# Final combine stage: the second partial-sum table is added by accumulating DMAs on the GpSimd queue instead of a separate load and a VectorE add

A Trainium2 kernel in raw Bass, reviewed for correctness before it was run.

## The reference

~~~python
import numpy as np
import jax
import jax.numpy as jnp
def _softmax(x, axis=-1):
    return jax.nn.softmax(x, axis=axis)
def _gelu(x):
    return jax.nn.gelu(x, approximate=True)
def _silu(x):
    return jax.nn.silu(x)
def _sigmoid(x):
    return jax.nn.sigmoid(x)
def _layernorm(x, axis=-1, eps=1e-05):
    m = jnp.mean(x, axis=axis, keepdims=True)
    v = jnp.var(x, axis=axis, keepdims=True)
    return (x - m) / jnp.sqrt(v + eps)
def _scatter_add(tgt, idx, src, axis=0):
    return tgt.at[idx].add(src)
def _segment_sum(src, seg, n):
    return jax.ops.segment_sum(src, seg, n)
kernel_name = 'mk_gps_d1_gnn_r8_b361db'
def setup_inputs(seed: int=0):
    np.random.seed(seed)
    _w = jnp.asarray
    def _rec_inputs():
        import jax
        import jax.numpy as jnp
        _gk = jax.random.key(seed)
        x = -0.0003713 + 1 * jax.random.normal(jax.random.fold_in(_gk, 1), (6250, 256), jnp.float32)
        src = jax.random.randint(jax.random.fold_in(_gk, 2), (100000,), 0, 6250, jnp.int32)
        dst = jax.random.randint(jax.random.fold_in(_gk, 3), (100000,), 0, 6250, jnp.int32)
        _o = jnp.argsort(dst, stable=True)
        src = src[_o]
        dst = dst[_o]
        edge_weight = -7.32377e-05 + 0.176746 * jax.random.normal(jax.random.fold_in(_gk, 12), (100000,), jnp.float32)
        return (x, src, dst, edge_weight)
    x, src, dst, edge_weight = _rec_inputs()
    def _L0_gnn_setup():
        import jax, jax.numpy as jnp
        import numpy as np
        N_NODES = 6250
        NNZ = 200000
        D_FEAT = 256
        key = jax.random.key(seed)
        k_x, k_v, k_r, k_c = jax.random.split(key, 4)
        x = jax.random.normal(k_x, (N_NODES, D_FEAT), dtype=jnp.float32)
        std = 1.0 / np.sqrt(NNZ / N_NODES)
        values = jax.random.normal(k_v, (NNZ,), dtype=jnp.float32) * std
        row = jax.random.randint(k_r, (NNZ,), 0, N_NODES, dtype=jnp.int64)
        col = jax.random.randint(k_c, (NNZ,), 0, N_NODES, dtype=jnp.int64)
        return {'x': x, 'values': values, 'row': row, 'col': col}
    _L0_gnn_all = _L0_gnn_setup()
    _L0_gnn_in = {k: v for k, v in _L0_gnn_all.items() if k in ()}
    del _L0_gnn_all
    def _L0_mix_setup():
        import jax, jax.numpy as jnp
        import numpy as np
        A, Bc, Cc = (0.5, 1.0, 1.0)
        H = 8
        EPS = 1e-12
        def _normalize(t):
            n = jnp.linalg.norm(t, axis=-1, keepdims=True)
            return t / jnp.maximum(n, EPS)
        key = jax.random.key(seed)
        ks = jax.random.split(key, 5)
        B, N, C = (8, 256, 256)
        D = C // H
        x = jax.random.normal(ks[0], (B, N, C), dtype=jnp.float32)
        Wqkv = jax.random.normal(ks[1], (3 * H * D, C), dtype=jnp.float32) * 0.02
        bqkv = jnp.zeros((3 * H * D,), dtype=jnp.float32)
        Wproj = jax.random.normal(ks[2], (C, H * D), dtype=jnp.float32) * 0.02
        bproj = jnp.zeros((C,), dtype=jnp.float32)
        temperature = jnp.ones((1, H, 1, 1), dtype=jnp.float32)
        return {'x': x, 'Wqkv': Wqkv, 'bqkv': bqkv, 'Wproj': Wproj, 'bproj': bproj, 'temperature': temperature}
    _L0_mix_all = _L0_mix_setup()
    _L0_mix_in = {k: v for k, v in _L0_mix_all.items() if k in ('Wqkv', 'bqkv', 'Wproj', 'bproj', 'temperature')}
    del _L0_mix_all
    def _L0_ffn_setup():
        import jax, jax.numpy as jnp
        import numpy as np
        B, S, H, F, E, K = (8, 512, 256, 512, 16, 2)
        EPS = 1e-05
        key = jax.random.key(seed)
        ks = jax.random.split(key, 9)
        sc = 0.02
        return {'x': jax.random.normal(ks[0], (B, S, H), dtype=jnp.float32), 'gate_w': jax.random.normal(ks[1], (H, E), dtype=jnp.float32) * sc, 'gate_b': jnp.zeros((E,), dtype=jnp.float32), 'w1': jax.random.normal(ks[2], (E, H, F), dtype=jnp.float32) * sc, 'b1': jnp.zeros((E, F), dtype=jnp.float32), 'w2': jax.random.normal(ks[3], (E, F, H), dtype=jnp.float32) * sc, 'b2': jnp.zeros((E, H), dtype=jnp.float32), 'gamma': jnp.ones((H,), dtype=jnp.float32), 'beta': jnp.zeros((H,), dtype=jnp.float32)}
    _L0_ffn_all = _L0_ffn_setup()
    _L0_ffn_in = {k: v for k, v in _L0_ffn_all.items() if k in ('gate_w', 'gate_b', 'w1', 'b1', 'w2', 'b2', 'gamma', 'beta')}
    del _L0_ffn_all
    return {'x': x, 'src': src, 'dst': dst, 'edge_weight': edge_weight, 'L0_mix_Wqkv': _L0_mix_in['Wqkv'], 'L0_mix_bqkv': _L0_mix_in['bqkv'], 'L0_mix_Wproj': _L0_mix_in['Wproj'], 'L0_mix_bproj': _L0_mix_in['bproj'], 'L0_mix_temperature': _L0_mix_in['temperature'], 'L0_ffn_gate_w': _L0_ffn_in['gate_w'], 'L0_ffn_gate_b': _L0_ffn_in['gate_b'], 'L0_ffn_w1': _L0_ffn_in['w1'], 'L0_ffn_b1': _L0_ffn_in['b1'], 'L0_ffn_w2': _L0_ffn_in['w2'], 'L0_ffn_b2': _L0_ffn_in['b2'], 'L0_ffn_gamma': _L0_ffn_in['gamma'], 'L0_ffn_beta': _L0_ffn_in['beta']}
def reference(x, src, dst, edge_weight, L0_mix_Wqkv, L0_mix_bqkv, L0_mix_Wproj, L0_mix_bproj, L0_mix_temperature, L0_ffn_gate_w, L0_ffn_gate_b, L0_ffn_w1, L0_ffn_b1, L0_ffn_w2, L0_ffn_b2, L0_ffn_gamma, L0_ffn_beta):
    import jax
    import jax.numpy as jnp
    def _L0_gnn_ref(x, values, row, col):
        import jax, jax.numpy as jnp
        import numpy as np
        N_NODES = 6250
        NNZ = 200000
        D_FEAT = 256
        msgs = values[:, None] * x[col]
        out = jax.ops.segment_sum(msgs, row, num_segments=N_NODES)
        return out
    def _L0_mix_ref(x, Wqkv, bqkv, Wproj, bproj, temperature):
        import jax, jax.numpy as jnp
        import numpy as np
        A, Bc, Cc = (0.5, 1.0, 1.0)
        H = 8
        EPS = 1e-12
        def _normalize(t):
            n = jnp.linalg.norm(t, axis=-1, keepdims=True)
            return t / jnp.maximum(n, EPS)
        B, N, C = x.shape
        D = C // H
        scale = float(D) ** 0.25
        qkv = (x @ Wqkv.T + bqkv).reshape(B, N, 3, H, D)
        qkv = jnp.transpose(qkv, (2, 0, 3, 1, 4))
        q, k, v = (qkv[0], qkv[1], qkv[2])
        q = q * scale
        v1 = jnp.concatenate([jnp.ones((B, H, N, 1), dtype=v.dtype), v], axis=-1)
        qn = _normalize(q) * (scale * temperature)
        kn = _normalize(k) * scale
        vN = v1 / N
        kv_mod = jnp.einsum('bhni,bhnj,bhne->bhije', kn, kn, vN)
        kv = jnp.einsum('bhnd,bhne->bhde', kn, vN)
        vsum = jnp.sum(vN, axis=-2)[:, :, None, :]
        y = A * jnp.einsum('bhni,bhnj,bhije->bhne', qn, qn, kv_mod) + scale ** 2 * Bc * jnp.einsum('bhnd,bhde->bhne', qn, kv) + scale ** 4 * Cc * vsum
        y_norm, y = (y[..., :1], y[..., 1:])
        y = y / y_norm
        out = jnp.transpose(y, (0, 2, 1, 3)).reshape(B, N, H * D)
        return out @ Wproj.T + bproj
    def _L0_ffn_ref(x, gate_w, gate_b, w1, b1, w2, b2, gamma, beta):
        import jax, jax.numpy as jnp
        import numpy as np
        B, S, H, F, E, K = (8, 512, 256, 512, 16, 2)
        EPS = 1e-05
        gate_logits = x @ gate_w + gate_b
        topk_vals, topk_idx = jax.lax.top_k(gate_logits, K)
        topk_w = jax.nn.softmax(topk_vals, axis=-1)
        h = jax.nn.relu(jnp.einsum('bsh,ehf->bsef', x, w1) + b1)
        expert_out = jnp.einsum('bsef,efh->bseh', h, w2) + b2
        sel = jnp.take_along_axis(expert_out, topk_idx[:, :, :, None], axis=2)
        moe = jnp.sum(topk_w[..., None] * sel, axis=2)
        y = x + moe
        mu = jnp.mean(y, axis=-1, keepdims=True)
        var = jnp.var(y, axis=-1, keepdims=True)
        return (y - mu) / jnp.sqrt(var + EPS) * gamma + beta
    xn = _layernorm(x, axis=-1)
    x = x + _L0_gnn_ref(xn, edge_weight, src, dst) + _L0_mix_ref(xn[None], L0_mix_Wqkv, L0_mix_bqkv, L0_mix_Wproj, L0_mix_bproj, L0_mix_temperature)[0]
    x = x + _L0_ffn_ref(_layernorm(x, axis=-1)[None], L0_ffn_gate_w, L0_ffn_gate_b, L0_ffn_w1, L0_ffn_b1, L0_ffn_w2, L0_ffn_b2, L0_ffn_gamma, L0_ffn_beta)[0]
    return x
_drawn_inputs = setup_inputs
def setup_inputs(seed=0):
    import zlib
    import numpy as np
    out = dict(_drawn_inputs(seed))
    spreads = {'L0_mix_bqkv': (0.0, 0.311),
     'L0_mix_bproj': (0.0, 0.1),
     'L0_mix_temperature': (1.0, 0.6),
     'L0_ffn_gate_b': (0.0, 0.1),
     'L0_ffn_b1': (0.0, 0.787),
     'L0_ffn_b2': (0.0, 0.1),
     'L0_ffn_gamma': (1.0, 0.2),
     'L0_ffn_beta': (0.0, 0.1)}
    factors = {'L0_mix_Wqkv': 27.416}
    for name, (base, spread) in spreads.items():
        noise = np.random.default_rng([zlib.crc32(name.encode()), seed]).standard_normal(out[name].shape)
        drawn = base * np.exp(spread * noise) if base else spread * noise
        out[name] = jnp.asarray(drawn.astype(out[name].dtype))
    for name, factor in factors.items():
        out[name] = (out[name] * factor).astype(out[name].dtype)
    return out
~~~

## The kernel before

This version passed the check below.

Parts that the change does not touch are left out, as marked.

~~~python
from contextlib import ExitStack
import concourse.bass as bass
from concourse import mybir
ALU = mybir.AluOpType
ACT = mybir.ActivationFunctionType
AX = mybir.AxisListType
F32 = mybir.dt.float32
I32 = mybir.dt.int32
BF16 = mybir.dt.bfloat16
U32 = mybir.dt.uint32
P = 128
N = 6250
E = 100000
C = 256
H, D = 8, 32
X = 16
F = 512
FC = F // P
NT = 50
NP = NT * P
EB = 8
GB = 12
NBK = 49
CT = 16
NCH = 49
ET = NCH * CT
assert ET * P >= E and NBK * P >= N
NB = 104
NRB = NB * EB // 64
assert NRB * 64 == NB * EB
DUMMY = 1024 * P
SPREAD = (N - P) // (P - 1)
assert SPREAD * (P - 1) + P - 1 < N
CW = CT * P + P
WID = NBK * CT
TG = 112
NTG = WID // TG
assert TG * NTG == WID and TG % CT == 0
BEND = [7, 14, 21, 28, 35, 42, 47, 49]
OHA = 6
CAP = (ET + 4) * P
LW = DUMMY + NBK * CAP
ROWS = 1 << 16
assert (DUMMY + NBK * CAP) // P < ROWS and NBK * ROWS + ROWS < 1 << 24 and DUMMY // P >= 2 * (NB * EB // 2) + 128
BIG = 16384
DW = 48
NK = NBK
QB = 4
NQB = (NK + QB - 1) // QB
SKIP = 3
KE = 4
KP = (NK - SKIP) * KE
EP = 416
assert EP % 2 == 0 and 2 * EP <= NB * EB and 2 * EP * P >= E + NBK * (P - 1)
TILES = -(-E // P)
OCTS, QUADS, PAIRED = (-(-(TILES - k * NBK) // (k + 1)) * (k + 1) // 2 for k in (7, 3, 1))
assert OCTS % 4 == 0 and (QUADS - OCTS) % 2 == 0
FINS = (4, 2, 2, 2)
QP = KP + sum(FINS)
PERS = (9, 9)
ENT = 4 * NBK
SCALE = float(D) ** 0.25
EPS_N = 1e-12
EPS_LN = 1e-5
U = 5
NU = NT // U
R = NP + P
ZW = C + 4
FT = 113
FTL = FT + 4
assert FT >= (2 * NK * P + X * (P - 1)) // P and FT % 4 == 1
ZR = X * R + 20 * P
def unit_tiles(u):
    return min(U, NK - u * U)
def width(b):
# ... lines 76 to 85 left out
GAPS = 7
# ... lines 87 to 101 left out
ORDER = pair_order()
PAIRS = len(ORDER)
def unit_edges(e):
    n = 4 if e < OCTS else 2 if e < QUADS else 1
    first = e - (e - (0 if e < OCTS else OCTS)) % n
    return range(first, first + n)
def sums(what, i):
    if what == "proj":
        return min(2, NK - i)
    if i != unit_edges(i)[-1]:
        return 0
    return 1 if i < PAIRED else 2
ADDS = [0]
for each in ORDER:
    ADDS.append(ADDS[-1] + sums(*each))
def banks():
    side, need, held, last, unit = {}, {}, [0, 0], 1, None
    for p, (what, i) in enumerate(ORDER):
        if what == "edge" and i != unit_edges(i)[0]:
            side[what, i] = unit
        else:
            last = 1 - (last if unit is None else unit)
            side[what, i] = last
            need[what, i] = held[last]
        held[side[what, i]] = ADDS[p + 1]
        if what == "edge":
            unit = None if sums(what, i) else side[what, i]
    return side, need
SIDE, OPEN = banks()
def program(nc, x, srcT, dstT, wT, wqkvT, bqkv, wprojT, bproj, temp, gate_w, gate_b, w1, b1T, w2, b2,
            gamma, beta, out):
    with ExitStack() as ctx:
        def sb(name, shape, dt=F32):
            return ctx.enter_context(nc.sbuf_tensor(name, shape, dt))
        def sem(name):
            return ctx.enter_context(nc.semaphore(name))
# ... lines 138 to 143 left out
        xn_dram = nc.dram_tensor("xn_dram", [NK * P, C], F32).ap()
        rec_dram = nc.dram_tensor("rec_dram", [2 * LW, 1], I32).ap()
        sort_dram = nc.dram_tensor("sort_dram", [NCH * 2 * CW, 1], I32).ap()
        z_dram = nc.dram_tensor("z_dram", [ZR, ZW], F32).ap()
        sum_dram = [nc.dram_tensor(f"sum_dram{k}", [NP + P, C], F32).ap() for k in range(2)]
# ... lines 149 to 173 left out
        std5 = sb("std5", [P, U])
        big = sb("big", [P, 2 * X * 1024])
        used = [0]
        def part(shape, dt=F32):
            n = 1
            for k in shape[1:]:
                n *= k
            a = big[:, used[0]:used[0] + n]
            used[0] += n
            if dt != F32:
                a = a.bitcast(dt)
            if len(shape) == 3:
                a = a.rearrange("p (a b) -> p a b", a=shape[1])
            if len(shape) == 4:
                a = a.rearrange("p (a b c) -> p a b c", a=shape[1], b=shape[2])
            return a
        wproj = part([P, 2, C])
        bproj_b = big[:, used[0]:used[0] + C]
        nrmq = part([P, NK, H])
        bprojE = part([P, C])
# ... lines 194 to 199 left out
        ssc = part([P, 2 * H])
        unsorted = big[:, used[0]:used[0] + 15 * P]
        assert 15 * P <= 3 * NB * EB
        dstA = part([P, NB * EB], I32)
# ... lines 204 to 216 left out
        KX = 1 + 2 * P
# ... lines 218 to 247 left out
        assert used[0] <= ROW0, used[0]
        rows = big[:, ROW0:].rearrange("p (t c) -> p t c", t=NK)
        used[0] = late0
        rg = [part([P, P]) for _ in range(NRB)]
# ... lines 252 to 331 left out
        selI = ohs0[:, 1536:2048].rearrange("p (s i) -> p s i", s=16)
        w1s = big[:, 0:X * 1024].rearrange("p (e c f) -> p e c f", e=X, c=2)
        w2s = big[:, X * 1024:2 * X * 1024].rearrange("p (e c f) -> p e c f", e=X, c=FC)
        mid = sb("mid", [P, 5128])
        zero = mid[:, 0:U * C]
# ... lines 337 to 345 left out
        pad0 = mid[:, 4200:4200 + ZW]
        spread = big[:, ROW0 + 44 * C:ROW0 + 48 * C].bitcast(I32)
        late = sb("late", [P, 912])
        zT = [late[:, 2 * P * k:2 * P * (k + 1)].rearrange("p (c n) -> p c n", c=2) for k in range(2)]
        wshift = late[:, 0:3 * C]
        tileB = late[0:1, 0:NB * EB].bitcast(I32)
        lg = sb("lg", [P, U, X])
        m8 = sb("m8", [P, U, 8])
        i8 = sb("i8", [P, U, 8], U32)
        idf = sb("idf", [P, U, 2])
        ranks = late[:, 512:912].rearrange("p (k n) -> p k n", k=5)
        oh = [ranks[:, k, :].rearrange("p (u e) -> p u e", u=U) for k in range(2)]
        cc, rk, pk = (ranks[:, k, :].rearrange("p (u e) -> p u e", u=U) for k in (2, 3, 4))
        csum = sb("csum", [P, X])
        posf = sb("posf", [P, U, 2])
        idxz = [sb(f"idxz{k}", [P, U, 2], I32) for k in range(3)]
        padrow = mid[:, 2264:2264 + ZW]
        zt = [mid[:, ZW * k:ZW * (k + 1)] for k in range(2)]
        b2t = [mid[:, 520 + 256 * k:776 + 256 * k] for k in range(2)]
        w1c = [mid[:, 1032 + 1024 * k:2056 + 1024 * k].rearrange("p (c f) -> p c f", c=2) for k in range(2)]
        hT = [mid[:, 3080 + 512 * k:3592 + 512 * k].rearrange("p (c n) -> p c n", c=FC) for k in range(2)]
        yo = [mid[:, 4104 + 256 * k:4360 + 256 * k] for k in range(4)]
        cntR = sb("cntR", [P, X])
        ntl = lg[:, 0, :]
        endt = lg[:, 1, :]
        shift = lg[:, 2, :]
        FTH = -(-FTL // 2)
        cmpt = mid[:, 3828:3828 + FTH * X].rearrange("p (t e) -> p t e", e=X)
        cmpc = mid[:, 3828:3828 + X * NT].rearrange("p (e j) -> p e j", e=X)
        assert FTH * X <= U * ZW
        tau = mid[:, 1920:1920 + FTL]
        thr = mid[:, 2040:2040 + NT]
        eregR = mid[0:1, 1400:1400 + FTL]
        stau = mid[0:1, 2096:2096 + FTL]
        rowI = late[0:1, 512:512 + FTL].bitcast(I32)
        expI = late[0:1, 512 + FTL:512 + 2 * FTL].bitcast(I32)
        etau = late[:, 512 + 2 * FTL:512 + 3 * FTL]
        tailI = late[0:1, 880:880 + X].bitcast(I32)
        zc = [big[:, U * C * u:U * C * (u + 1)].rearrange("p (u c) -> p u c", u=U) for u in range(NU)]
        z1 = [big[:, U * C * (NU + u):U * C * (NU + u + 1)].rearrange("p (u c) -> p u c", u=U) for u in range(NU)]
        gamma_b = big[:, 2 * U * C * NU:2 * U * C * NU + C]
        bank = [ctx.enter_context(nc.psum_tensor(f"bank{k}", [P, 512], F32)) for k in range(4)]
        bqk = ctx.enter_context(nc.psum_tensor("bqk", [P, 1024], F32))
        b67 = ctx.enter_context(nc.psum_tensor("b67", [P, 1024], F32))
        b6, b7 = b67[:, 0:512], b67[:, 512:1024]
        ps_xT = bqk[:, 3 * C:4 * C]
        ps_csum = bank[0][:]
        ps_pair = [b6, b7]
        ps_rank = [bqk[:, 0:WID], b67[:, 0:WID]]
        ps_tt = bank[2][0:TG, 0:NTG]
        ps_tot = bank[3][:, 0:2 * NBK]
        ps_perm = bank[0][:, 0:P]
        ps_fold = bank[1][0:32, 0:P]
        ps_bkt = b67[0:1, 0:NB * EB]
        ps_rec = [(b6, b7)[k][:, 0:P] for k in range(2)]
        ps_bp = bank[1][:, 0:C]
        ps_Y = bqk[:, 0:512]
        ps_X = bqk[:, 512:1024]
        ps_zT = [b6[:, 0:C], b7[:, 0:C]]
        ps_lg = [bank[0][:, 0:U * X], bank[3][:, 0:U * X]]
        ps_rk = bank[1][:, 0:U * X]
        ps_cnt = bank[2][:, 0:X]
        ps_hT = [bank[2], bank[3]]
        ps_y2 = [bqk[:, 0:C], bqk[:, 512:512 + C]]
        s_const = sem("s_const")
        s_cload = sem("s_cload")
        s_zz = sem("s_zz")
        s_rz = sem("s_rz")
        s_bp = sem("s_bp")
        s_bpe = sem("s_bpe")
        s_B = sem("s_B")
        s_tt = sem("s_tt")
        s_ttS = sem("s_ttS")
        s_rank = sem("s_rank")
        s_tot = sem("s_tot")
# ... lines 421 to 505 left out
        ZST = [16 * len(range(k, NU, 3)) for k in range(3)]
        ZSC = [sum(32 * unit_tiles(u) for u in range(k, NU, 3)) for k in range(3)]
# ... lines 508 to 522 left out
        f_meta = sem("f_meta")
        s_ysc = sems("s_ysc", 4)
        s_xb = sem("s_xb")
        s_zl = sems("s_zl", 2 + (NU - 2) // 2)
        s_cst = sem("s_cst")
        s_crt = sem("s_crt")
# ... lines 529 to 534 left out
        NCONST = 30
        NFIRST = 21
        NCLOAD = 16 * 9
        block = ctx.enter_context(nc.Block())
        def load_group(u):
            return u if u < 2 else 1 + u // 2
        def unit_rows(table, u, n):
            return table[u * U * P:(u + 1) * U * P, :].rearrange("(p r) c -> p r c", r=U)[:, 0:n, :]
        @block.sync
        def _(sp):
# ... lines 545 to 571 left out
            for c in range(NCH):
# ... lines 573 to 579 left out
                if NU + 2 <= c < 2 * NU + 2:
                    a = U * (c - NU - 2)
                    sp.dma_start(sum_dram[1][a * P:(a + U) * P, :].rearrange("(p r) c -> p (r c)", p=P), zero).then_inc(s_zz, 16)
                if c == 2 * NU + 2:
                    for k in range(2):
                        sp.dma_start(sum_dram[k][NP:NP + P, :], zero[:, 0:C]).then_inc(s_zz, 16)
                    sp.dma_start(z_dram[X * R:, :].rearrange("(r p) c -> p r c", p=P),
                                 pad0.unsqueeze(1).broadcast_to([P, 20, ZW])).then_inc(s_pz, 16)
            def load_w(m, e):
                if m == 1:
                    sp.dma_start(w1s[:, e], w1[e].rearrange("(c p) f -> p c f", p=P)).then_inc(s_w, 16)
                else:
                    sp.dma_start(w2s[:, e], w2[e].rearrange("(c p) f -> p c f", p=P)).then_inc(s_w, 16)
            for e in range(4, X):
# ... lines 594 to 596 left out
            pieces = [(1, e) for e in range(X)] + [(2, e) for e in range(4)]
            per = -(-len(pieces) // NU)
            for u in range(NU):
                for m, e in pieces[per * u:per * (u + 1)]:
                    load_w(m, e)
                n = unit_tiles(u)
                sp.wait_ge(s_z, u * U + n)
                sp.dma_start(unit_rows(sum_dram[0], u, n), zt5[u % 3][:, 0:n, 0:C]).then_inc(s_zst[u % 3], 16)
            sp.wait_ge(s_dz, 4)
            sp.wait_ge(s_tab, 1)
            for e in range(X // 2):
                row = sp.value_load(tailI[0:1, e:e + 1], min_val=0, max_val=X * R - P)
                sp.dma_start(z_dram[ds(row, P), :], padrow).then_inc(s_tail, 16)
            for k in range(3):
                sp.wait_ge(s_zsc[k], ZSC[k])
            sp.wait_ge(s_tail, 16 * X)
            sp.wait_ge(s_pz, 16)
            sp.wait_ge(s_tab, 2)
            def load_z(t, k):
                row = sp.value_load(rowI[0:1, ds(t, 1)], min_val=0, max_val=ZR - P)
                sp.dma_start(zt[k], z_dram[ds(row, P), :]).then_inc(s_ztin[k], 16)
            def load_b2(t, k):
                ex = sp.value_load(expI[0:1, ds(t, 1)], min_val=0, max_val=X - 1)
                sp.dma_start(b2t[k], bass.AP(tensor=b2.tensor, offset=b2.offset + ex * C, ap=[[0, P], [1, C]])).then_inc(s_b2in[k], 16)
            for k in range(2):
                load_z(k, k)
            load_b2(0, 0)
            with sp.Fori(0, FT // 4) as i:
                for k in range(4):
                    t = 4 * i + k
                    sp.wait_ge(f_zT, t + 1)
                    sp.wait_ge(f_meta, t + 1)
                    load_z(t + 2, k % 2)
                    sp.wait_ge(f_yo, t + 2)
                    load_b2(t + 1, (k + 1) % 2)
            for k in range(2):
                sp.wait_ge(s_ztin[k], 16 * (FT // 2 + 1))
                sp.wait_ge(s_b2in[k], 16 * (FT // 2 + 1 - k))
            for k in range(4):
                sp.wait_ge(s_ysc[k], 16 * len(range(k, FT, 4)))
            sp.wait_ge(f_w, FT + 2)
            for k in range(3):
                sp.wait_ge(s_zst[k], ZST[k])
            for u in range(NU):
                n = unit_tiles(u)
                for k, a in ((0, zc[u]), (1, z1[u])):
                    sp.dma_start(a[:, 0:n, :], unit_rows(sum_dram[k], u, n)).then_inc(s_zl[load_group(u)], 16)
                if u == 0:
                    sp.dma_start(gamma_b, gamma.partition_broadcast(P)).then_inc(s_gb, 16)
            for u in range(NU):
                sp.wait_ge(s_fo, u + 1)
                n = unit_tiles(u)
                sp.dma_start(out[u * U * P:(u * U + n) * P, :].rearrange("(u p) c -> p u c", p=P), zc[u][:, 0:n, :]).then_inc(s_ost, 16)
            sp.wait_ge(s_ost, 16 * NU)
        @block.gpsimd
        def _(pool):
            n = [0]
            def done(ins):
                n[0] += 1
                ins.then_inc(s_const, 1)
            def masked(t, pattern, op, base, cm, fill, also=None):
                pool.wait_ge(s_const, n[0])
                done(pool.affine_select(out=t, in_=t, pattern=pattern, compare_op=op, fill=fill, base=base,
                                        channel_multiplier=cm))
            done(pool.memset(eps[:], EPS_LN))
            done(pool.iota(tokU[:], [[1, U]], base=0, channel_multiplier=U, allow_small_or_imprecise_dtypes=True))
            pool.memset(zero, 0.0).then_inc(s_zero, 1)
            done(pool.memset(ident[:], 0.0))
            done(pool.memset(upper[:], 1.0))
            done(pool.memset(ones[:], 1.0))
            done(pool.memset(blk, 1.0))
            done(pool.memset(vmask, 1.0))
            done(pool.iota(iota16[:], [[1, X]], base=0, channel_multiplier=0, allow_small_or_imprecise_dtypes=True))
            done(pool.iota(base16[:], [[R, X]], base=0, channel_multiplier=0, allow_small_or_imprecise_dtypes=True))
            done(pool.iota(iotaP, [[1, P]], base=0, channel_multiplier=0, allow_small_or_imprecise_dtypes=True))
            done(pool.iota(iotaBf, [[1, NBK], [0, CT]], base=0, channel_multiplier=0, allow_small_or_imprecise_dtypes=True))
            done(pool.iota(pidx, [[0, 1]], base=0, channel_multiplier=1, allow_small_or_imprecise_dtypes=True))
            done(pool.iota(pidxI, [[0, 1]], base=0, channel_multiplier=1))
            done(pool.iota(colj, [[64, NRB]], base=0, channel_multiplier=1, allow_small_or_imprecise_dtypes=True))
            done(pool.memset(hi64, 0.0))
            done(pool.memset(triF, 1.0))
            done(pool.iota(iotaC, [[1, CT]], base=BIG // P, channel_multiplier=0, allow_small_or_imprecise_dtypes=True))
# ... lines 679 to 705 left out
            def fetch_batch(m):
                k, end = m % 2, BEND[m]
                first = BEND[m - 1] if m else 0
                pool.wait_ge(s_idxs, m + 1)
                for c in range(first, end):
# ... lines 711 to 716 left out
            def move(c):
                m = batch_of(c)
                j = c - (BEND[m - 1] if m else 0)
                pool.wait_ge(s_win[j], 16 * (m + 1))
                if c:
                    pool.wait_ge(s_scat, 16 * c)
                pool.indirect_dma_start(out=rec_dram, in_=win[7 * (m % 2) + j].bitcast(I32), in_offset=None,
                                        out_offset=bass.IndirectOffsetOnAxis(ap=idxs[m % 2][:, j:j + 1], axis=0)
                                        ).then_inc(s_scat, 16)
            last = len(BEND) - 1
            for m in range(last):
                fetch_batch(m)
                for c in range(BEND[m - 1] if m else 0, BEND[m] - (2 if m == last - 1 else 0)):
                    move(c)
            fetch_batch(last)
# ... lines 732 to 748 left out
                    pool.wait_ge(s_recs, t // 64 + 1)
                if t >= GB and t % 2 == 0:
                    pool.wait_ge(s_pair, ORDER["edge", (t - GB) // 2] + 1)
                pool.indirect_dma_start(out=gx[t % GB], out_offset=None, in_=xn_dram,
                                        in_offset=bass.IndirectOffsetOnAxis(ap=dstA[:, t:t + 1], axis=0)
                                        ).then_inc(s_gath[t // 2 % (GB // 2)], 16)
            def scatter_z(u, k):
                pool.wait_ge(s_idxz, u + 1)
                pool.sem_inc(s_here, 1)
                for j in range(unit_tiles(u)):
                    for m in range(2):
                        pool.indirect_dma_start(out=z_dram, in_=zt5[k][:, j, :], in_offset=None,
                                                out_offset=bass.IndirectOffsetOnAxis(ap=idxz[k][:, j, m:m + 1], axis=0)
                                                ).then_inc(s_zsc[k], 16)
            pool.wait_ge(s_gst, 1)
            pool.memset(padrow, 0.0).then_inc(s_dz, 1)
            pool.iota(thr, [[P, NT]], base=0, channel_multiplier=0, allow_small_or_imprecise_dtypes=True).then_inc(s_dz, 1)
            pool.iota(tau, [[1, FTL]], base=0, channel_multiplier=0, allow_small_or_imprecise_dtypes=True).then_inc(s_dz, 1)
            pool.wait_ge(s_dz, 3)
            pool.iota(padrow[:, C:C + 1], [[0, 1]], base=NP, channel_multiplier=1, allow_small_or_imprecise_dtypes=True).then_inc(s_dz, 1)
            for u in range(NU):
                scatter_z(u, u % 3)
            pool.wait_ge(s_gb, 16)
            for k in range(3):
                pool.wait_ge(s_zst[k], ZST[k])
            for t in range(FT):
                pool.wait_ge(f_ys, t + 1)
                if t >= 2:
                    pool.wait_ge(s_ysc[(t - 2) % 4], 16 * ((t - 2) // 4 + 1))
                pool.indirect_dma_start(out=sum_dram[t % 2], in_=yo[t % 4], in_offset=None,
                                        out_offset=bass.IndirectOffsetOnAxis(ap=idxy[t % 4][:, 0:1], axis=0),
                                        compute_op=ALU.add).then_inc(s_ysc[t % 4], 16)
                if 4 <= t < 4 + NK:
                    mine = acc[:, t - 4, :]
                    pool.tensor_tensor(mine, mine, beta_b[:], ALU.add).then_inc(s_xb, 1)
            pool.wait_ge(s_gb, 32)
            for u in range(NU):
                pool.wait_ge(s_fn, u + 1)
                n = unit_tiles(u)
                pool.tensor_tensor(zc[u][:, 0:n, :], zc[u][:, 0:n, :], gamma_b.unsqueeze(1).broadcast_to([P, n, C]), ALU.mult).then_inc(s_gm, 1)
        @block.scalar
        def _(act):
            act.dma_start(wqkv, wqkvT.rearrange("(c p) n -> p c n", p=P)).then_inc(s_cload, 16)
            act.dma_start(wproj, wprojT.rearrange("(c p) n -> p c n", p=P)).then_inc(s_cload, 16)
            act.dma_start(bqkv_b, bqkv[0:2 * C].partition_broadcast(P)).then_inc(s_cload, 16)
            act.dma_start(bvT, bqkv[2 * C:3 * C].rearrange("(c p) -> p c", p=P), allow_slow_non_contiguous=True).then_inc(s_cload, 16)
            act.dma_start(bproj_b, bproj.partition_broadcast(P)).then_inc(s_cload, 16)
            act.dma_start(temp_b, temp.partition_broadcast(P)).then_inc(s_cload, 16)
            act.dma_start(gb_b[:], gate_b.partition_broadcast(P)).then_inc(s_cload, 16)
            act.dma_start(gw[:], gate_w.rearrange("(c p) n -> p c n", p=P)).then_inc(s_cload, 16)
            act.dma_start(b1c[:], b1T).then_inc(s_cload, 16)
            act.sem_inc(f_zTe, 2)
            act.sem_inc(f_hTe, 2)
            act.wait_ge(s_const, 1)
            def answer(q, out_, in_, func, **kw):
                act.wait_ge(s_ask, q + 1)
                act.activation(out_, in_, func, **kw).then_inc(s_act, 1)
            NORM_ASKS = 2 * NU
            def unit_root(u, q):
                answer(q, std5[:], mv[:, ds(u * U, U), 1:2].rearrange("p u o -> p (u o)"), ACT.Sqrt, bias=eps[:])
            def norm_rows(u):
                act.wait_ge(s_ask, 2 * u + 2)
                for j in range(min(U, NK - u * U)):
                    t = u * U + j
                    row = rows[:, ds(t, 1), :].rearrange("p o c -> p (o c)")
                    a = act.activation(row, acc[:, ds(t, 1), :].rearrange("p o c -> p (o c)"), ACT.Identity, scale=rstd[:, ds(t, 1)], bias=nbias[:, ds(t, 1)])
                a.then_inc(s_xn, 1)
            act.wait_ge(s_const, NCONST)
            def sort_totals(c):
                act.wait_ge(s_tt, c + 1)
                if c >= 2:
                    act.wait_ge(s_tot, c - 1)
                act.activation(ttS[c % 2][0:TG, 0:NTG], ps_tt, ACT.Copy).then_inc(s_ttS, 1)
            def sort_table(c):
                m = batch_of(c)
                act.wait_ge(s_tot, c + 1)
                if m >= 2:
                    act.wait_ge(s_idxs, m - 1)
                act.activation(ntab[m % 2][:, c - (BEND[m - 1] if m else 0), :], ps_tot, ACT.Copy).then_inc(s_totS, 1)
            def sort_perm(c):
                act.wait_ge(s_perm, c + 1)
# ... lines 830 to 929 left out
            def query_half(z):
# ... lines 931 to 952 left out
                features(3)
                for i in range(5, len(mine)):
                    ahead(i)
            turn_q(0)
            for z in range(2 * NQB):
                query_half(z)
            def gate_root(u):
                act.wait_ge(s_gst, u + 1)
                n = unit_tiles(u)
                act.activation(std5[:, 0:n], mv[:, u * U:u * U + n, 1:2].rearrange("p u o -> p (u o)"), ACT.Sqrt, bias=eps[:]
                               ).then_inc(s_grt, 1)
            def gate_z(u):
                k = u % 3
                act.wait_ge(s_gsc, u + 1)
                if u >= 3:
                    act.wait_ge(s_zst[k], 16 * (u // 3))
                    act.wait_ge(s_zsc[k], 32 * U * (u // 3))
                for j in range(unit_tiles(u)):
                    t = u * U + j
                    act.activation(zt5[k][:, j, 0:C], acc[:, t, :], ACT.Identity, scale=rstd[:, t:t + 1], bias=nbias[:, t:t + 1]
                                   ).then_inc(s_z, 1)
            def gate_exp(u):
                act.wait_ge(s_df, u + 1)
                n = unit_tiles(u)
                act.activation(ew[:, 0:n], df[:, 0:n], ACT.Exp).then_inc(s_ew, 1)
            def gate_turn(u):
                for j in range(unit_tiles(u)):
                    g = (U * (u % 2) + j) % 2
                    act.wait_ge(s_zTp, u * U + j + 1)
# ... lines 982 to 1013 left out
            for t in range(1, 4):
                expert(t, t)
                weigh(t - 1, t - 1)
            with act.Fori(1, FT // 4) as i:
                for k in range(4):
                    t = 4 * i + k
                    expert(t, k)
                    weigh(t - 1, (k - 1) % 4)
            expert(FT - 1, 0, more=False)
            weigh(FT - 2, 3)
            weigh(FT - 1, 0)
            def combine_root(u):
                act.wait_ge(s_cst, u + 1)
                n = unit_tiles(u)
                act.activation(std5[:, 0:n], mv[:, u * U:u * U + n, 1:2].rearrange("p u o -> p (u o)"), ACT.Sqrt, bias=eps[:]
                               ).then_inc(s_crt, 1)
            def combine_rows(u):
                act.wait_ge(s_csc, u + 1)
                for j in range(unit_tiles(u)):
                    t = u * U + j
                    a = act.activation(zc[u][:, j, :], zc[u][:, j, :], ACT.Identity, scale=rstd[:, t:t + 1], bias=nbias[:, t:t + 1])
                a.then_inc(s_fn, 1)
            for u in range(NU):
# ... lines 1037 to 1039 left out
        def _(v):
# ... lines 1041 to 1097 left out
            def places(m):
                k = m % 2
                first = BEND[m - 1] if m else 0
                w = BEND[m] - first
                v.wait_ge(s_totS, BEND[m])
                if m:
                    at = mark(v.tensor_copy(brun[:, 0, :], brun[:, BEND[m - 1] - (BEND[m - 2] if m > 1 else 0), :]))
                    need(at)
                N_ = ntab[k][:, 0:w, 0:NBK]
                S_ = ntab[k][:, 0:w, NBK:2 * NBK]
# ... lines 1108 to 1444 left out
            def scales(u, root, done_):
                n = unit_tiles(u)
                cols = slice(u * U, u * U + n)
                v.wait_ge(root, u + 1)
# ... lines 1449 to 1451 left out
            def gate_front(u):
                n = unit_tiles(u)
                row_stats(lambda j: tile(u * U + j), u, n)
                v.sem_inc(s_gst, 1)
            def gate_back(u):
                k = u % 3
                n = unit_tiles(u)
                mine = [P, n, X]
                ohn = [oh[m][:, 0:n, :] for m in range(2)]
# ... lines 1461 to 1469 left out
                    v.wait_ge(s_ew, u)
                v.tensor_tensor(df[:, 0:n], m8[:, 0:n, 1], m8[:, 0:n, 0], ALU.subtract).then_inc(s_df, 1)
                join()
                link(v.tensor_copy(idf[:, 0:n], i8[:, 0:n, 0:2]))
                for m in range(2):
                    mark(v.tensor_tensor(ohn[m], iota16[:].unsqueeze(1).broadcast_to(mine),
                                         idf[:, 0:n, m:m + 1].broadcast_to(mine), ALU.is_equal))
                join()
                link(v.tensor_tensor(cc[:, 0:n], ohn[0], ohn[1], ALU.add))
                v.sem_inc(s_cc, 1)
                mark(v.tensor_reduce(csum[:], cc[:, 0:n].rearrange("p u e -> p e u"), AX.X, ALU.add))
                mark(v.tensor_scalar(idcol[:], tokU[:], float(u * U * P), None, ALU.add))
                if u < NU - 1:
                    scales(u + 1, s_grt, s_gsc)
                if u >= 3:
                    v.wait_ge(s_zsc[k], 32 * U * (u // 3))
                join()
                mark(v.tensor_copy(zt5[k][:, 0:n, C], idcol[:, 0:n]))
                mark(v.tensor_copy(zt5[k][:, 0:n, C + 1], idf[:, 0:n, 0]))
                v.wait_ge(s_ew, u + 1)
                link(v.tensor_scalar(wsum[:, 0:n], ew[:, 0:n], 1.0, None, ALU.add))
                link(v.reciprocal(wsum[:, 0:n], wsum[:, 0:n]))
                link(v.tensor_tensor(wlow[:, 0:n], ew[:, 0:n], wsum[:, 0:n], ALU.mult))
                mark(v.tensor_tensor(zt5[k][:, 0:n, C + 2], wsum[:, 0:n], wlow[:, 0:n], ALU.subtract))
                mark(v.tensor_copy(zt5[k][:, 0:n, C + 3], wlow[:, 0:n]))
                v.wait_ge(s_rk, u + 1)
                mark(v.tensor_tensor(crun[:], crun[:], csum[:], ALU.add))
                link(v.tensor_tensor(rk[:, 0:n], ps_rk[:, 0:n * X].rearrange("p (u e) -> p u e", u=n),
                                     base16[:].unsqueeze(1).broadcast_to(mine), ALU.add))
                for m in range(2):
                    link(v.tensor_tensor(pk[:, 0:n], rk[:, 0:n], ohn[m], ALU.mult))
                    link(v.tensor_reduce(posf[:, 0:n, m:m + 1], pk[:, 0:n], AX.X, ALU.add))
                v.tensor_copy(idxz[k][:, 0:n], posf[:, 0:n]).then_inc(s_idxz, 1)
            def combine_front(u):
                n = unit_tiles(u)
                v.wait_ge(s_zl[load_group(u)], 32 if u < 2 else 64)
                link(v.tensor_tensor(zc[u][:, 0:n, :], zc[u][:, 0:n, :], z1[u][:, 0:n, :], ALU.add))
                row_stats(lambda j: zc[u][:, j, :], u, n)
                v.sem_inc(s_cst, 1)
            def combine_out(u):
                v.wait_ge(s_gm, u + 1)
                n = unit_tiles(u)
                v.tensor_tensor(zc[u][:, 0:n, :], zc[u][:, 0:n, :], acc[:, u * U:u * U + n, :], ALU.add).then_inc(s_fo, 1)
            body_steps = {}
            v.wait_ge(s_const, NFIRST)
            mark(v.memset(ssc[:, 0:H], (EPS_N / SCALE) ** 2))
            mark(v.memset(ssc[:, H:2 * H], EPS_N ** 2))
            mark(v.memset(crun[:], 0.0))
            join()
            sort_setup()
            for c in range(NCH):
                sort_chunk(c)
                if c == 0:
                    v.wait_ge(s_cload, NCLOAD)
                    mark(v.tensor_copy(fac, temp_b))
                    v.wait_ge(s_bp, 1)
                    v.tensor_tensor(bprojE, bproj_b, ps_bp, ALU.add).then_inc(s_bpe, 1)
            v.wait_ge(s_zz, 16 * (NU + 2))
            sort_finish()
            v.wait_ge(s_xn, NU)
            for k in range(2):
                link(v.memset(kx[k][:, :, 0:1], 1.0))
            for s in range(SKIP):
                key_turn(s)
            unpack()
            v.wait_ge(s_bktld, 1)
            weights(0)
            weights(1)
            for s in range(SKIP, NK):
                key_turn(s)
            v.wait_ge(s_nq, NK)
            scale_queries(0)
# ... lines 1542 to 1583 left out
            def meta(t, k, i):
                v.wait_ge(s_ztin[k % 2], 32 * i + 16 * (k // 2 + 1))
                k, i = k % 4, i + k // 4
                if not (isinstance(i, int) and i == 0):
                    v.wait_ge(s_ysc[k], 16 * i)
                mark(v.tensor_copy(idxy[k][:], zt[k % 2][:, C:C + 1]))
                link(v.scalar_tensor_tensor(out=wmask[:], in0=zt[k % 2][:, C + 1:C + 2], scalar=etau[:, ds(t, 1)],
# ... lines 1591 to 1612 left out
            expert_four(0, True)
            loop(1, FT // 4, expert_four)
            v.wait_ge(f_y, FT)
            v.wait_ge(s_b2in[0], 16 * (FT // 2 + 1))
            v.tensor_tensor(yo[0], ps_y2[0], b2t[0], ALU.add).then_inc(f_yo, 1)
            v.wait_ge(s_xb, NK)
# ... lines 1619 to 1625 left out
        def _(pe):
# ... lines 1627 to 1666 left out
            def fold(c):
                pe.wait_ge(s_perm4, c + 1)
                if c:
                    pe.wait_ge(s_foldS, c)
                else:
                    pe.wait_ge(s_bpe, 1)
                pe.matmul(ps_fold, fold4, perm4[c % 2], start=True, stop=True).then_inc(s_fold, 1)
# ... lines 1674 to 1700 left out
            def edge(e):
# ... lines 1702 to 1705 left out
                for j in range(2):
# ... lines 1707 to 1711 left out
                    if e < PAIRED:
                        a = pe.matmul(to[:, 0:C], wd[t % (2 * EB)], gx[t % GB], start=(e == unit[0] and j == 0),
                                      stop=(e == unit[-1] and j == 1), skip_group_check=True)
                    else:
                        a = pe.matmul(to[:, C * j:C * (j + 1)], wd[t % (2 * EB)], gx[t % GB], start=True, stop=True, skip_group_check=True)
                a.then_inc(s_pair, 1)
# ... lines 1718 to 1729 left out
            def moments(s, part_):
# ... lines 1731 to 1735 left out
                if part_ < 2:
                    for j in range(4):
                        h = 4 * part_ + j
                        pe.matmul(bank[part_][D * j:D * (j + 1), :], vb[k][:, D * h:D * (h + 1)],
                                  kk[k][:, h].rearrange("p s i -> p (s i)"), start=(s == 0), stop=(s == NK - 1),
                                  skip_group_check=True)
                else:
                    for c in range(2):
                        pe.matmul(bank[2 + c][:, 0:KX], vb[k][:, P * c:P * (c + 1)], kx[k][:, c, :], start=(s == 0), stop=False,
# ... lines 1745 to 1890 left out
            def logits(u, k):
                n = unit_tiles(u)
                def turn(j):
                    g = (U * k + j) % 2
# ... lines 1895 to 1907 left out
            def rank(u):
                n = unit_tiles(u)
                mine = ps_rk[:, 0:n * X]
                pe.wait_ge(s_cc, u + 1)
# ... lines 1912 to 1945 left out
            hidden(0, 0)
            with pe.Fori(0, FT // 4) as i:
                for k in range(4):
                    t = 4 * i + k
# ... lines 1950 to 1958 left out
                    a.then_inc(f_y, 1)
            ex = pe.value_load(expI[0:1, FT - 1:FT], min_val=0, max_val=X - 1)
            pe.wait_ge(f_hTe, FT + 2)
            pe.wait_ge(f_yo, FT)
            for c in range(FC):
                a = pe.matmul(ps_y2[0], hT[0][:, c, :], w2s[:, ds(ex, 1), c, :].rearrange("p o f -> p (o f)"),
                              start=(c == 0), stop=(c == FC - 1))
            a.then_inc(f_y, 1)
def kernel(x, src, dst, edge_weight, L0_mix_Wqkv, L0_mix_bqkv, L0_mix_Wproj, L0_mix_bproj, L0_mix_temperature,
# ... lines 1968 to 1989 left out
    args = [nc.dram_tensor(k, a.shape, mybir.dt.from_np(a.dtype), kind="ExternalInput").ap() for k, a in arrays.items()]
    args.append(nc.dram_tensor("y_out", (NK * P, C), F32, kind="ExternalOutput").ap())
# ... lines 1992 to 1995 left out
~~~

## The change

The combine stage needs `sum_dram[0] + sum_dram[1]` for each of ten units. The change drops the `z1` buffers and the VectorE add. SP loads the first table into `zc[u]`, and GpSimd then issues a DMA with `accum_op=ALU.add` that adds the second table in place. The four `s_ysc` semaphores, free once the scatters are done, signal these DMAs. Four are issued ahead, and one more is issued per trip of the gamma loop.

~~~diff
--- before.py
+++ after.py
@@ -381,9 +381,8 @@
         expI = late[0:1, 512 + FTL:512 + 2 * FTL].bitcast(I32)
         etau = late[:, 512 + 2 * FTL:512 + 3 * FTL]
         tailI = late[0:1, 880:880 + X].bitcast(I32)
         zc = [big[:, U * C * u:U * C * (u + 1)].rearrange("p (u c) -> p u c", u=U) for u in range(NU)]
-        z1 = [big[:, U * C * (NU + u):U * C * (NU + u + 1)].rearrange("p (u c) -> p u c", u=U) for u in range(NU)]
         gamma_b = big[:, 2 * U * C * NU:2 * U * C * NU + C]
         bank = [ctx.enter_context(nc.psum_tensor(f"bank{k}", [P, 512], F32)) for k in range(4)]
         bqk = ctx.enter_context(nc.psum_tensor("bqk", [P, 1024], F32))
         b67 = ctx.enter_context(nc.psum_tensor("b67", [P, 1024], F32))
@@ -638,10 +637,9 @@
             for k in range(3):
                 sp.wait_ge(s_zst[k], ZST[k])
             for u in range(NU):
                 n = unit_tiles(u)
-                for k, a in ((0, zc[u]), (1, z1[u])):
-                    sp.dma_start(a[:, 0:n, :], unit_rows(sum_dram[k], u, n)).then_inc(s_zl[load_group(u)], 16)
+                sp.dma_start(zc[u][:, 0:n, :], unit_rows(sum_dram[0], u, n)).then_inc(s_zl[load_group(u)], 16)
                 if u == 0:
                     sp.dma_start(gamma_b, gamma.partition_broadcast(P)).then_inc(s_gb, 16)
             for u in range(NU):
                 sp.wait_ge(s_fo, u + 1)
@@ -780,10 +778,20 @@
                                         compute_op=ALU.add).then_inc(s_ysc[t % 4], 16)
                 if 4 <= t < 4 + NK:
                     mine = acc[:, t - 4, :]
                     pool.tensor_tensor(mine, mine, beta_b[:], ALU.add).then_inc(s_xb, 1)
+            def second_sums(u):
+                n = unit_tiles(u)
+                pool.wait_ge(s_zl[load_group(u)], 16 if u < 2 else 32)
+                pool.dma_start(zc[u][:, 0:n, :], unit_rows(sum_dram[1], u, n), accum_op=ALU.add).then_inc(s_ysc[u % 4], 16)
+            for k in range(4):
+                pool.wait_ge(s_ysc[k], 16 * len(range(k, FT, 4)))
+            for u in range(4):
+                second_sums(u)
             pool.wait_ge(s_gb, 32)
             for u in range(NU):
+                if u + 4 < NU:
+                    second_sums(u + 4)
                 pool.wait_ge(s_fn, u + 1)
                 n = unit_tiles(u)
                 pool.tensor_tensor(zc[u][:, 0:n, :], zc[u][:, 0:n, :], gamma_b.unsqueeze(1).broadcast_to([P, n, C]), ALU.mult).then_inc(s_gm, 1)
         @block.scalar
@@ -1501,10 +1509,9 @@
                     link(v.tensor_reduce(posf[:, 0:n, m:m + 1], pk[:, 0:n], AX.X, ALU.add))
                 v.tensor_copy(idxz[k][:, 0:n], posf[:, 0:n]).then_inc(s_idxz, 1)
             def combine_front(u):
                 n = unit_tiles(u)
-                v.wait_ge(s_zl[load_group(u)], 32 if u < 2 else 64)
-                link(v.tensor_tensor(zc[u][:, 0:n, :], zc[u][:, 0:n, :], z1[u][:, 0:n, :], ALU.add))
+                v.wait_ge(s_ysc[u % 4], 16 * (len(range(u % 4, FT, 4)) + u // 4 + 1))
                 row_stats(lambda j: zc[u][:, j, :], u, n)
                 v.sem_inc(s_cst, 1)
             def combine_out(u):
                 v.wait_ge(s_gm, u + 1)
~~~

## The check

The check is the build for the chip, then a run in the instruction-level simulator with its race detector on. The run must end, and the outputs must be finite and agree with the reference within bounds. The ways it can end:

A. it passes
B. a data race: two accesses to the same memory (SBUF, PSUM or DRAM) that nothing orders, a PSUM bank conflict among them
C. a semaphore race: a wait that different increments can meet, or an increment or clear that is not ordered with a wait and can change what the wait sees
D. deadlock or hang: instructions wait on each other for ever, whether the build finds the cycle, the simulator stops, or the run times out
E. NaN or inf turns up in an output or on the way
F. wrong values: finite, but they differ from the reference by more than the check allows
G. a read of memory that was never written or still holds another tile's data, or an access out of bounds
H. the build refuses the kernel: no space, an operand or instruction that the hardware rules do not allow, or a check of the builder such as low-precision accumulation
I. the chip stops the program with an error

## The review, before the run

**Semaphore `s_ysc` (highest risk).** FT is 113, so the scatters leave the four semaphores at 16·29 = 464 and 16·28 = 448 (three times). `second_sums(u)` adds 16 to `s_ysc[u % 4]`. `combine_front(u)` waits for `16 * (len(range(u % 4, FT, 4)) + u // 4 + 1)`. For units 0, 4 and 8 that is 480, 496 and 512, so the totals agree.

The open question is whether two of these DMAs can be in flight on one semaphore. Pool issues units 0 to 3 and waits for `s_gb` at 32. It then enters the loop at u = 0, where `second_sums(u + 4)` stands before `pool.wait_ge(s_fn, u + 1)`.

Unit 4 is therefore issued with no wait on unit 0's accumulation. Its only gates are `s_gb`, which is the gamma load, and `s_zl[3] >= 32`, which is SP's loads of units 4 and 5. SP issues all its loads back to back, so neither gate implies that unit 0's DMA has landed.

Both DMAs then add to `s_ysc[0]` from 464. VectorE's wait for 480 can be met by, for example, 10 engine completions of unit 0 and 6 of unit 4. `row_stats` would then read `zc[0]` while part of the second table is still missing.

The Trainium skill (DMA: Bandwidth & Descriptors) gives this very case: two in-flight DMAs sharing a semaphore can satisfy the earlier wait early. It also says that sharing a queue does not order completion.

A look-ahead of four over four semaphores needs unit u to be finished before unit u + 4 is issued. The wait that would show this, `s_fn >= 1`, comes one line too late. For u = 1 against 5, Pool has only `s_fn >= 1`, which speaks of unit 0. Whether that is enough depends on VectorE's order in lines not shown.

The older code avoids this. The scatter at t waits for t − 2 before issuing, so t − 4 has landed. `s_zl` waits always cover a whole load group.

**Earlier waits on `s_ysc`.** SP's wait for the totals precedes its `zc` loads, and `second_sums` needs those loads through `s_zl`. The new increments cannot meet SP's wait. Pool's own wait for the totals precedes its first new increment. VectorE's `meta` waits belong to the earlier expert loop. These are safe.

**`s_zl`.** Groups 0 and 1 hold one load (16), and groups 2 to 5 hold two (32). Pool waits `16 if u < 2 else 32`, the whole group each time. Safe.

**`zc[u]` and `sum_dram[1]`.** SP's write to `zc[u]` is ordered before the accumulate by `s_zl`. Pool waits for all four scatter totals before it reads `sum_dram[1]`. The weights under `zc` are released by SP's `f_w` wait, which reaches Pool through `s_zl`. The gamma multiply waits for `s_fn`. The read in `combine_front` hangs on the doubtful wait.

**Deadlock.** Pool's new waits depend on SP's loads, which depend on the scatters that Pool has already issued. The `s_fn` chain for unit u needs accumulation u, issued earlier. No cycle.

**Shapes and build.** Both sides are [128, n, 256] fp32, with n = 5, or 4 for unit 9. Source rows stay inside the table. An accumulating DMA belongs on GpSimd, as written. `gamma_b` keeps its offset of 25600, and with 256 columns it fits inside 32768.

**Numerics and initialisation.** It is the same fp32 sum of two terms. Both tables are initialised before the accumulation begins.

**Least trusted place:** `second_sums(u + 4)` ahead of `pool.wait_ge(s_fn, u + 1)`, with u = 0 and u = 4 both on `s_ysc[0]`. In-order simulated timing could still give right numbers, but a race detector should object to the wait for 480.

A 9%, B 6%, C 79%, D 1%, E 0.5%, F 1.5%, G 0.5%, H 2%, I 0.5%.

Forecast: C

## The result

The version failed with a semaphore race.

~~~text
SemaphoreRace: DVE (I-20079) waits for semaphore $237 s_ysc0 >= 480, which can be met by Pool (I-5113) (incremented it to 464), Pool (I-5119) (incremented it to 480) and also by Pool (I-5113) (incremented it to 464), Pool (I-5128) (incremented it to 496): on hardware the wait may pass after either.
~~~

## The repair

A later version passed the same check. Against the failing version:

~~~diff
--- before.py
+++ after.py
@@ -783,21 +783,21 @@
                 n = unit_tiles(u)
                 pool.wait_ge(s_zl[load_group(u)], 16 if u < 2 else 32)
                 pool.dma_start(zc[u][:, 0:n, :], unit_rows(sum_dram[1], u, n), accum_op=ALU.add).then_inc(s_ysc[u % 4], 16)
             for k in range(4):
                 pool.wait_ge(s_ysc[k], 16 * len(range(k, FT, 4)))
             for u in range(4):
                 second_sums(u)
             pool.wait_ge(s_gb, 32)
             for u in range(NU):
+                pool.wait_ge(s_fn, u + 1)
                 if u + 4 < NU:
                     second_sums(u + 4)
-                pool.wait_ge(s_fn, u + 1)
                 n = unit_tiles(u)
                 pool.tensor_tensor(zc[u][:, 0:n, :], zc[u][:, 0:n, :], gamma_b.unsqueeze(1).broadcast_to([P, n, C]), ALU.mult).then_inc(s_gm, 1)
         @block.scalar
         def _(act):
             act.dma_start(wqkv, wqkvT.rearrange("(c p) n -> p c n", p=P)).then_inc(s_cload, 16)
             act.dma_start(wproj, wprojT.rearrange("(c p) n -> p c n", p=P)).then_inc(s_cload, 16)
             act.dma_start(bqkv_b, bqkv[0:2 * C].partition_broadcast(P)).then_inc(s_cload, 16)
             act.dma_start(bvT, bqkv[2 * C:3 * C].rearrange("(c p) -> p c", p=P), allow_slow_non_contiguous=True).then_inc(s_cload, 16)
             act.dma_start(bproj_b, bproj.partition_broadcast(P)).then_inc(s_cload, 16)
~~~

## Why

**The fault.** `second_sums(u)` signals `s_ysc[u % 4]`, so units 0, 4 and 8 share `s_ysc[0]`. The prologue `for u in range(4):` issues units 0 to 3. The loop then runs, in this order:

`if u + 4 < NU:` / `second_sums(u + 4)` / `pool.wait_ge(s_fn, u + 1)`

On the first trip, unit 4 is issued before Pool waits for anything that depends on unit 0's accumulation. The two waits between unit 3's DMA and unit 4's are `pool.wait_ge(s_gb, 32)`, the gamma load, and `s_zl[3] >= 32`, SP's loads of units 4 and 5. Neither says that unit 0's accumulating DMA has landed.

**The arithmetic.** FT is 113, so `s_ysc[0]` receives 29 scatter increments and stands at 464. Unit 0 adds 16 (480) and unit 4 adds 16 (496). In `combine_front(0)` VectorE waits for 16·(29 + 0 + 1) = 480. Pool has already waited for 464 before the first new DMA. Either unit 0 or unit 4 can therefore supply the next 16.

**The tool's numbers.** They fit a count in which each wait and each DMA takes one number:

- I-5113 is the scatter of t = 112.
- 5114 to 5117 are the four waits on the scatter totals.
- 5118 is the `s_zl` wait, and I-5119 is unit 0's DMA.
- 5120 to 5125 are units 1 to 3, a wait and a DMA each.
- 5126 is the `s_gb` wait, 5127 the `s_zl` wait, and I-5128 is unit 4's DMA.

The message says that 480 can be met by I-5113 with I-5119 or by I-5113 with I-5128. That is unit 0 or unit 4. The "496" is the value unit 4 left in this run, after unit 0 had been counted.

**The repair.** It moves `pool.wait_ge(s_fn, u + 1)` above `second_sums(u + 4)` and changes nothing else. `s_fn` reaches u + 1 when ScalarE finishes `combine_rows(u)`, which starts with `act.wait_ge(s_csc, u + 1)`. That value comes after VectorE has passed `combine_front(u)`, whose wait on `s_ysc[u % 4]` shows that unit u has landed. Part of this chain, the end of `scales` and the order of the combine calls, is in lines left out.

So when unit u + 4 is issued, the wait for unit u has already passed, and only one new increment can meet the next wait on that semaphore. This is a cure: it adds the missing order and leaves the race detector nothing ambiguous. Four accumulations may still be outstanding, one per semaphore.

No cycle arises. `s_fn >= u + 1` needs the accumulation of unit u, which was issued in the prologue or on trip u − 4. The passing run agrees.

**Not part of the fault.** Dropping `z1`, the new `s_zl` thresholds, the wait for the scatter totals and the `accum_op` DMA all remain in the version that passed.

**Not settled.** The message shown names one race. In the failing version, trip u issued unit u + 4 after waiting for `s_fn >= u`. Whether units 1 and 5, or 4 and 8, were also ambiguous depends on the order of VectorE's combine calls, which is left out. Whether the failing version would have produced wrong numbers in the simulator is not shown, nor what the later wait costs in time.

## On a chip

It could do harm. By the Trainium skill (DMA: Bandwidth & Descriptors), each of the 16 engines posts its own increment and two in-flight DMAs on one semaphore can fill an earlier wait, so VectorE could read `zc[0]` before all of unit 0's rows of `sum_dram[1]` had been added, with wrong values and no error. No chip run of this kernel is shown, and how often unit 4's completions would overtake unit 0's is not known.

## The review in hindsight

The review was right in letter and in place. The deciding step was to set the number of semaphores against the number of DMAs issued: "A look-ahead of four over four semaphores needs unit u to be finished before unit u + 4 is issued." It then looked for a line that gives this order and found that `s_gb` and `s_zl[3]` do not, while `pool.wait_ge(s_fn, u + 1)` stands "one line too late". That is the line the repair moves.

It first checked that the totals agree (480, 496, 512) and did not stop there. Correct totals say nothing about which increment meets the wait. The contrast with the scatter loop, where waiting on t − 2 means t − 4 has landed, showed that the same four semaphores had been used safely before. For units 1 and 5 it left the answer open because the VectorE order is in lines left out, which the single reported race does not contradict.

## What to carry to other kernels

When a prefetch rotates over k semaphores, check that the wait proving item u complete stands before the issue of item u + k, not only before the use of item u. Correct final counts are not enough: for each wait, list every increment that may be in flight at that moment, and there must be only one way to reach the value. Issuing DMAs in order on one queue does not replace that wait when a later wait counts only some of those in flight, because their completions are not ordered.
